# A change to a kernel

A Trainium2 kernel in raw Bass for eight cores. Each change is traced through the code before it is run; then its result is given, and at the end why.

## The inputs

From the reference program:

~~~python
kernel_name = 'mk_seq_postln_d1_jaxref_1024_0c76b8'
def setup_inputs(seed: int = 0):
    np.random.seed(seed)
    _w = jnp.asarray
    def _L0_attn_setup():
        import jax, jax.numpy as jnp
        import numpy as np
        B, S, D = (4, 2048, 1024)
        DK, DV = (1024, 1024)
        key = jax.random.key(seed)
        ks = jax.random.split(key, 5)
        x = jax.random.normal(ks[0], (B, S, D), dtype=jnp.float32)
        scale = 1.0 / np.sqrt(D)
        Wq = jax.random.normal(ks[1], (D, DK), dtype=jnp.float32) * scale
        Wk = jax.random.normal(ks[2], (D, DK), dtype=jnp.float32) * scale
        Wv = jax.random.normal(ks[3], (D, DV), dtype=jnp.float32) * scale
        Wo = jax.random.normal(ks[4], (DV, DV), dtype=jnp.float32) * (1.0 / np.sqrt(DV))
        return {'x': x, 'Wq': Wq, 'Wk': Wk, 'Wv': Wv, 'Wo': Wo}
    _L0_attn_in = _L0_attn_setup()
    def _L0_ffn_setup():
        import jax, jax.numpy as jnp
        import numpy as np
        EMBED_DIM = 1024
        HIDDEN_DIM = 4096
        NUM_EXPERTS = 8
        TOP_K = 2
        key = jax.random.key(seed)
        ks = jax.random.split(key, 4)
        std1 = float(np.sqrt(2.0 / EMBED_DIM))
        std2 = float(np.sqrt(2.0 / HIDDEN_DIM))
        x = jax.random.normal(ks[0], (1, 2048, EMBED_DIM), dtype=jnp.float32)
        w_router = jax.random.normal(ks[1], (EMBED_DIM, NUM_EXPERTS), dtype=jnp.float32) * 0.02
        w1 = jax.random.normal(ks[2], (NUM_EXPERTS, EMBED_DIM, HIDDEN_DIM), dtype=jnp.float32) * std1
        b1 = jnp.zeros((NUM_EXPERTS, HIDDEN_DIM), dtype=jnp.float32)
        w2 = jax.random.normal(ks[3], (NUM_EXPERTS, HIDDEN_DIM, EMBED_DIM), dtype=jnp.float32) * std2
        b2 = jnp.zeros((NUM_EXPERTS, EMBED_DIM), dtype=jnp.float32)
        return {'x': x, 'w_router': w_router, 'w1': w1, 'b1': b1, 'w2': w2, 'b2': b2}
    _L0_ffn_in = _L0_ffn_setup()
    _d = {
        "L0_attn_x": _L0_attn_in["x"],
        "L0_attn_Wq": _L0_attn_in["Wq"],
        "L0_attn_Wk": _L0_attn_in["Wk"],
        "L0_attn_Wv": _L0_attn_in["Wv"],
        "L0_attn_Wo": _L0_attn_in["Wo"],
        "L0_ffn_w_router": _L0_ffn_in["w_router"],
        "L0_ffn_w1": _L0_ffn_in["w1"],
        "L0_ffn_b1": _L0_ffn_in["b1"],
        "L0_ffn_w2": _L0_ffn_in["w2"],
        "L0_ffn_b2": _L0_ffn_in["b2"],
    }
    _x0 = _d["L0_attn_x"]
    _d["L0_attn_x"] = jax.random.normal(jax.random.fold_in(jax.random.key(seed), 1), (8, 4096, 1024), dtype=_x0.dtype)
    del _x0
    return _d
~~~

## The kernel

This version passes the check below. Parts that the changes do not touch are left out, as marked.

~~~python
import numpy as np
import ml_dtypes
import concourse.bass as bass
import concourse.mybir as mybir
from concourse.bass_utils import run_bass_kernel_spmd
F32 = mybir.dt.float32
BF16 = mybir.dt.bfloat16
U32 = mybir.dt.uint32
AF = mybir.ActivationFunctionType
ALU = mybir.AluOpType
AX = mybir.AxisListType
S = 4096
DM = 1024
DH = 4096
NE = 8
DC = DM // 128
HC = DH // 128
NT = S // 128
NG = NT // 2
NEG = -1.0e30
EPS = 1e-5
STAGES = [(12, 4), (8, 2), (7, 1)]
NS = sum(n for n, _ in STAGES)
NBIG = STAGES[0][0]
W2KEEP = 6
NW2D = HC - 4 * W2KEEP
CONV_FLIGHT = 3
def blocks_of(qt):
    return qt // 4 + 1
def blocks_before(qt):
    return sum(blocks_of(t) for t in range(qt))
def strips_of(g):
    return g // 2 + 1
def strips_before(g):
    return sum(strips_of(i) for i in range(g))
def build_nc():
    nc = bass.Bass("TRN2", target_bir_lowering=False)
    T, V, A, G, SP = nc.tensor, nc.vector, nc.scalar, nc.gpsimd, nc.sync
    def dram_in(name, shape):
        return nc.dram_tensor(name, shape, F32, kind="ExternalInput").ap()
    def dram(name, shape, dt):
        return nc.dram_tensor(name, shape, dt, kind="Internal").ap()
# ... lines 43 to 47 left out
    wr_h = dram_in("wr", [DM, NE])
    w1_h = dram_in("w1", [NE, DM, DH])
    b1_h = dram_in("b1", [NE, DH])
    w2_h = dram_in("w2", [NE, DH, DM])
    b2_h = dram_in("b2", [NE, DM])
    y_h = nc.dram_tensor("y", [S, DM], F32, kind="ExternalOutput").ap()
# ... lines 54 to 56 left out
    x1_h = dram("x1_dram", [S, DM], BF16)
    list_h = dram("places", [NE * S, 2], U32)
    og_h = dram("og", [2 * S, DM], BF16)
    f32 = np.float32
    ar = np.arange
    eye_c = nc.inline_tensor(np.eye(128, dtype=ml_dtypes.bfloat16), "eyec")
    eye8_c = nc.inline_tensor(np.eye(8, dtype=f32), "eye8c")
    tri_c = nc.inline_tensor(np.where(ar(128)[None, :] <= ar(128)[:, None], 0.0, NEG)
                             .astype(ml_dtypes.bfloat16), "tric")
    before_c = nc.inline_tensor(np.triu(np.ones((128, 128)), 1).astype(ml_dtypes.bfloat16), "beforec")
    ones_c = nc.inline_tensor(np.ones((128, 128), dtype=ml_dtypes.bfloat16), "onesc")
    sacc_c = nc.inline_tensor(np.tile(32.0 * ar(8), (128, 1)).astype(ml_dtypes.bfloat16), "saccc")
    none_c = nc.inline_tensor(np.full((128, 512), 1 << 24, dtype=np.uint32), "nonec")
    token = (128 * ar(NT)[None, :] + ar(128)[:, None])[:, :, None]
    tok_c = nc.inline_tensor(np.stack([np.broadcast_to(token, (128, NT, 2)),
                                       2 * token + ar(2)[None, None, :]], -1)
                             .reshape(128, NT * 4).astype(np.uint32), "tokc")
    rows = lambda v: np.tile(np.asarray(v, f32).reshape(1, -1), (128, 1))
    parts = [
# ... lines 76 to 83 left out
        ("e99", rows(ar(8) - 99.0)),
        ("p4", (128.0 * ar(4)[None, :] + ar(128)[:, None]).astype(f32)),
        ("p", ar(128)[:, None].astype(f32)),
        ("eps", np.full((128, 1), EPS, f32)),
        ("pw2", (128.0 * ar(4 * W2KEEP, HC)[None, :] + ar(128)[:, None]).astype(f32)),
        ("pw1", (ar(4)[:, None] + 512.0 * ar(8)[None, :]).reshape(1, 32) + 4.0 * ar(128)[:, None]),
    ]
    at, col = {}, 0
    for n, a in parts:
        at[n] = slice(col, col + a.shape[1])
        col += a.shape[1]
    cst_c = nc.inline_tensor(np.concatenate([a.astype(f32) for _, a in parts], 1), "cstc")
    def sem(name):
        return nc.alloc_semaphore(name)
    def sbt(name, shape, dt):
        return nc.alloc_sbuf_tensor(name, shape, dt)
# ... lines 100 to 102 left out
    before = sbt("before", [128, 128], BF16)
    ones = sbt("ones", [128, 128], BF16)
    cst = sbt("cst", [128, col], F32)
# ... lines 106 to 128 left out
    def attention_memory():
        with nc.sbuf_tensor("x_tm", [128, NT, DM], BF16) as x_tm, \
                nc.sbuf_tensor("xT", [128, 8, DC, 512], BF16) as xT, \
                nc.sbuf_tensor("wvo", [128, DC, DM], BF16) as wvo:
            def prep():
                with nc.sbuf_tensor("wa", [128, DC, DM], BF16) as wa, \
                        nc.sbuf_tensor("wkq", [128, 2 * DC, DM], BF16) as wkq:
                    return wa, wkq
            def loop():
                with nc.sbuf_tensor("row", [128, 3, S], BF16) as row, \
                        nc.sbuf_tensor("pT", [128, 2, 4, 256], BF16) as pT, \
                        nc.sbuf_tensor("uT", [128, DC, 256], BF16) as uT, \
                        nc.sbuf_tensor("xr32", [128, 2, DM], F32) as xr32, \
                        nc.sbuf_tensor("x1t", [128, 2, DM], BF16) as x1t, \
                        nc.sbuf_tensor("x1T", [128, 2, DC, 128], BF16) as x1T, \
                        nc.sbuf_tensor("gq_sb", [128, 2, DC, 256], BF16) as gq:
                    return row, pT, uT, xr32, x1t, x1T, gq
# ... lines 146 to 149 left out
    wk_raw, wqT = wkq[:, 0:DC, :], wkq[:, DC:2 * DC, :]
    def flat(ap):
        return ap.rearrange("p a b c -> p (a b c)")
    wv_raw = flat(xT[:, 2:4]).rearrange("p (a b) -> p a b", b=DM)
    wo_raw = flat(xT[:, 4:6]).rearrange("p (a b) -> p a b", b=DM)
# ... lines 155 to 160 left out
    def expert_memory():
        with nc.sbuf_tensor("hT", [128, HC, 512], BF16) as hT, \
                nc.sbuf_tensor("w1_sb", [128, 4, DC, 1024], BF16) as w1, \
                nc.sbuf_tensor("w2_sb", [128, 8, 4, DM], BF16) as w2, \
                nc.sbuf_tensor("idx", [128, NS, 4], U32) as idx, \
                nc.sbuf_tensor("lst", [128, NS, 4, 2], U32) as lst, \
                nc.sbuf_tensor("widx", [128, NS], U32) as widx, \
                nc.sbuf_tensor("w1idx", [128, NBIG, 4, DC], U32) as w1idx, \
                nc.sbuf_tensor("w2idx", [128, NS, NW2D], U32) as w2idx, \
                nc.sbuf_tensor("ohj", [128, NS, NE], F32) as ohj, \
                nc.sbuf_tensor("b1x", [128, HC, NE], F32) as b1x, \
                nc.sbuf_tensor("b1j", [128, 2, HC], F32) as b1j, \
                nc.sbuf_tensor("xr_sb", [128, 4, DM], BF16) as xr, \
                nc.sbuf_tensor("xgT", [128, DC, 512], BF16) as xgT, \
                nc.sbuf_tensor("orow", [128, 4, DM], BF16) as orow, \
                nc.sbuf_tensor("wT", [24, S], BF16) as wT:
            return hT, w1, w2, idx, lst, widx, w1idx, w2idx, ohj, b1x, b1j, xr, xgT, orow, wT
    (hT, w1, w2, idx, lst, widx, w1idx, w2idx, ohj, b1x, b1j, xr, xgT, orow, wT) = expert_memory()
    scratch = hT[:].rearrange("p a b -> p (a b)").bitcast(F32)
    scol = 0
    def cut(*shape):
        nonlocal scol
        n = int(np.prod(shape))
        ap = scratch[:, scol:scol + n]
        scol += n
        if len(shape) == 2:
            ap = ap.rearrange("p (a b) -> p a b", b=shape[1])
        return ap
    mt_n = cut(8)
    mt_T = cut(8, 32)
    mt_left = cut(8)
    mt_done = cut(8)
    mt_full = cut(8)
    mt_rest = cut(8)
    mt_m = cut(8, 16)
    mt_from = cut(8)
    mt_cnt = cut(8)
    mt_v = cut(32)
    mt_hi = cut(32)
    mt_lo = cut(32)
    mt_u = cut(32)
    mt_t = cut(32)
    mt_ge = cut(12, 32)
    mt_M = cut(12, 32)
    mt_base = cut(NS)
    mt_end = cut(NS)
    mt_e = cut(NS + 1)
    mt_oe = cut(12, 8)
    mt_idx = cut(NS, 4)
    mt_pen = cut(NS, 4)
    mt_same = cut(NS)
    mt_w = cut(NS)
    mt_w1 = cut(NBIG, 32)
    mt_w2 = cut(NS, NW2D)
    mt_w24 = cut(NT * 12).bitcast(BF16).rearrange("p (t e) -> p t e", e=24)
    NCB = 8
    c_x1 = w1[:].rearrange("p a b c -> p (a b c)").rearrange("p (a b) -> p a b", b=DM)
    cbuf = w2[:].rearrange("p a b c -> p (a b c)")
    c_ab = cbuf[:, 0:2 * NCB * DM].rearrange("p (a k b) -> p a k b", k=2, b=DM)
    c_y = cbuf[:, 2 * NCB * DM:2 * NCB * DM + 6 * DM].bitcast(F32).rearrange("p (a b) -> p a b", b=DM)
    c_d = cbuf[:, 2 * NCB * DM + 6 * DM:2 * NCB * DM + 6 * DM + 512].rearrange("p (a b) -> p a b", b=128)
    bS = nc.alloc_psum_tensor("bS", [128, 2, 512], F32)
    bT = nc.alloc_psum_tensor("bT", [128, 512], F32)
    bR = nc.alloc_psum_tensor("bR", [128, 512], F32)
    bU = nc.alloc_psum_tensor("bU", [128, 4, 512], F32)
# ... lines 226 to 230 left out
    def hidden_bank(k, c):
        b = c % 5 if c < HC - 3 else c - (HC - 3)
        return bH[b] if b < 3 else bU[:, 2 * (tiles_before[k] % 2) + b - 3, :]
    def hidden_before(k, c):
        if c < 3:
            return HC * (k - 1) + HC - 3 + c + 1 if k else 0
        if c < 5:
            return HC * (k - 1) + HC - 3 if k else 0
        return HC * k + (c - 5 if c < HC - 3 else c - 4) + 1
    def c_sum(t):
        return bS[:] if t % 3 == 2 else bU[:, 2 * (t % 3):2 * (t % 3) + 2, :]
    s_const = sem("consts_in")
    s_wr = sem("wr_in")
# ... lines 244 to 286 left out
    s_meta = sem("dve_big_slots_table")
    s_meta2 = sem("dve_slot_table")
    s_w24 = sem("dve_w24")
    s_wT = sem("pe_wT")
# ... lines 291 to 315 left out
    TR = ([("wq", c) for c in range(8)] + [("wk", c) for c in range(8)] +
          [("wv", c) for c in range(8)] + [("x", t) for t in range(NT)])
    MM = ([("a", c, h) for c in range(8) for h in range(2)] +
# ... lines 319 to 322 left out
    def copied(count, even):
        return (count + 1) // 2 if even else count // 2
    def tr_source(k):
        kind, c = k
        if kind == "x":
            return lambda d: x_tm[:, c, d * 128:(d + 1) * 128]
        src = {"wq": wa, "wk": wk_raw, "wv": wv_raw}[kind]
        return lambda d: src[:, c, d * 128:(d + 1) * 128]
    def tr_target(k):
        kind, c = k
        if kind == "x":
            return xT[:, c // 4, :, (c % 4) * 128:(c % 4 + 1) * 128]
        dst = {"wq": wqT, "wk": wkT, "wv": wvT}[kind]
        return dst[:, :, c * 128:(c + 1) * 128]
    def mm_target(k):
        kind, c, h = k
        if kind == "g":
            return gst[:, c % 4, h, :]
        return {"a": wa, "vo": wvo}[kind][:, c, h * 512:(h + 1) * 512]
    tiles = [m for n, m in STAGES for _ in range(n)]
    tiles_before = [sum(tiles[:i]) for i in range(NS + 1)]
    def pe_program():
        def transposes(k):
            i = tr_at[k]
            if i >= 4:
                T.wait_ge(s_trA if i % 2 == 0 else s_trV, copied(i - 3, i % 2 == 0))
            src = tr_source(k)
            for d in range(8):
                ins = T.transpose(bU16[:, i % 4, d * 128:(d + 1) * 128], src(d), eye[:])
            ins.then_inc(s_tr, 1)
        def product(k, left, right):
            i = mm_at[k]
            if i >= 2:
                T.wait_ge(s_mmA if i % 2 == 0 else s_mmV, copied(i - 1, i % 2 == 0))
            for d in range(DC):
                ins = T.matmul(bS[:, i % 2, :], left(d), right(d), start=(d == 0),
                               stop=(d == DC - 1))
            ins.then_inc(s_mm, 1)
        def all_copied(count):
            T.wait_ge(s_trA, copied(count, True))
            T.wait_ge(s_trV, copied(count, False))
        def all_products_out(count):
            T.wait_ge(s_mmA, copied(count, True))
            T.wait_ge(s_mmV, copied(count, False))
        T.wait_ge(s_const, 16 * 9)
        for c in range(HC):
            ins = T.transpose(bT[:, c * 8:(c + 1) * 8], b1raw[0:8, c * 128:(c + 1) * 128], eye8[:])
        ins.then_inc(s_b1, 1)
# ... lines 371 to 401 left out
        def scores(qt, first=0, last=8):
            if qt % 2 == 0 and first == 0:
                T.wait_ge(s_gq[(qt // 2) % 2], 16 * (qt // 4 + 1))
            for b in range(first, min(last, blocks_of(qt))):
# ... lines 406 to 447 left out
        def x1_transposes(qt):
            T.wait_ge(s_x1, qt + 1)
            if qt % 2 == 0:
                T.wait_ge(s_pos, qt // 2)
            else:
                T.wait_ge(s_R1a, qt)
            for d in range(DC):
                ins = T.transpose(bR16[:, d * 128:(d + 1) * 128],
                                  x1t[:, qt % 2, d * 128:(d + 1) * 128], eye[:])
            ins.then_inc(s_R1, 1)
        def logits(g):
            T.wait_ge(s_R1a, 2 * g + 2)
            for t in range(2):
                for d in range(DC):
                    ins = T.matmul(bR[:, t * 8:(t + 1) * 8], x1T[:, t, d, :], wr_sb[:, d, :],
                                   start=(d == 0), stop=(d == DC - 1))
            ins.then_inc(s_R2, 1)
        def ranks(g):
            T.wait_ge(s_sel, g + 1)
            for t in range(2):
                o = bR[:, 16 + t * 8:24 + t * 8]
                T.matmul(o, before[:], sel[:, t, :], start=True, stop=False)
                if t:
                    T.matmul(o, ones[:], sel[:, 0, :], start=False, stop=False)
                ins = T.matmul(o, ones[:], sacc[:], start=False, stop=True)
            ins.then_inc(s_R3, 1)
        def attention_out(g):
            T.wait_ge(s_Ua, g + 1)
            T.wait_ge(s_Uv, g + 1)
            for t in range(2):
                for h in range(2):
                    for d in range(DC):
                        ins = T.matmul(bU[:, 2 * t + h, :], uT[:, d, t * 128:(t + 1) * 128],
                                       wvo[:, d, h * 512:(h + 1) * 512], start=(d == 0),
                                       stop=(d == DC - 1))
                ins.then_inc(s_O, 1)
# ... lines 484 to 519 left out
        ins.then_inc(s_wT, 1)
        def rows_transposes(k, i):
            m = tiles_before[k] + i
            if i == 0:
                T.wait_ge(s_xr, 16 * tiles_before[k + 1])
            if m >= 1:
                T.wait_ge(s_Xv, m)
            for d in range(DC):
                ins = T.transpose(bX16[:, d * 128:(d + 1) * 128],
                                  xr[:, i, d * 128:(d + 1) * 128], eye[:])
            ins.then_inc(s_X, 1)
        def hidden(k):
            n = 128 * tiles[k]
            T.wait_ge(s_Xv, tiles_before[k + 1])
            for c in range(HC):
                i = HC * k + c
                if c % 8 == 0:
                    T.wait_ge(s_w1[c // 8], w1_count(k))
                if hidden_before(k, c):
                    T.wait_ge(s_gelu, hidden_before(k, c))
                if c == 3 and tiles_before[k] >= 2:
                    T.wait_ge(s_Fv, tiles_before[k] - 1)
                for d in range(DC):
                    ins = T.matmul(hidden_bank(k, c)[:, 0:n],
                                   w1[:, c // 8, d, (c % 8) * 128:(c % 8 + 1) * 128],
                                   xgT[:, d, 0:n], start=(d == 0), stop=(d == DC - 1))
                ins.then_inc(s_h, 1)
        def expert_out(k, i):
            m = tiles_before[k] + i
            if m >= 2:
                T.wait_ge(s_Fv, m - 1)
            for c in range(HC):
                if i == 0:
                    T.wait_ge(s_gelu, HC * k + max(c, HC - 4) + 1)
                    if c % 4 == 0:
                        T.wait_ge(s_w2[c // 4], 16 * (k + 1) * (1 if c // 4 < W2KEEP else 4))
                for h in range(2):
                    ins = T.matmul(bU[:, 2 * (m % 2) + h, :], hT[:, c, i * 128:(i + 1) * 128],
                                   w2[:, c // 4, c % 4, h * 512:(h + 1) * 512],
                                   start=(c == 0), stop=(c == HC - 1))
                if i == tiles[k] - 1 and c % 4 == 3 and c < HC - 1:
                    ins.then_inc(s_w2f, 1)
            ins.then_inc(s_F, 1)
        T.wait_ge(s_meta, 1)
        T.wait_ge(s_wTa, 1)
        for i in range(tiles[0]):
            rows_transposes(0, i)
        for k in range(NS):
            hidden(k)
            for i in range(tiles[k]):
                if k + 1 < NS and i < tiles[k + 1]:
                    rows_transposes(k + 1, i)
                expert_out(k, i)
        T.wait_ge(s_Fv, tiles_before[NS])
        for t in range(NT):
            if t % 8 == 0:
                T.wait_ge(s_cx[t // 8], 16)
            T.wait_ge(s_ca[t % NCB], 16 * (t // NCB + 1))
            T.wait_ge(s_cd, t + 1)
            if t >= 3:
                T.wait_ge(s_cy, t - 2)
            for h in range(2):
                o = c_sum(t)[:, h, :]
                hs = slice(h * 512, (h + 1) * 512)
                T.matmul(o, eye[:], c_x1[:, t, hs], start=True, stop=False)
                T.matmul(o, c_d[:, 2 * (t % 2), :], c_ab[:, t % NCB, 0, hs], start=False, stop=False)
# ... lines 586 to 588 left out
    def w1_count(k):
        return 16 * (DC * min(k + 1, NBIG) + max(0, k + 1 - NBIG))
    def dve_program():
        vv = 0
        def own(ins):
            nonlocal vv
            ins.then_inc(s_own, 1)
            vv += 1
            V.wait_ge(s_own, vv)
        V.wait_ge(s_const, 16 * 9)
        V.wait_ge(s_b1, 1)
        V.tensor_copy(out=b1T[:].rearrange("p a b -> p (a b)"), in_=bT[:, 0:HC * NE]).then_inc(s_b1v, 1)
        own(V.tensor_copy(out=b2cut[:, 0, :], in_=b2raw))
        own(V.tensor_sub(b2raw, b2raw, b2cut[:, 0, :]))
        own(V.tensor_copy(out=b2cut[:, 1, :], in_=b2raw))
        own(V.tensor_sub(b2raw, b2raw, b2cut[:, 1, :]))
        V.tensor_copy(out=b2cut[:, 2, :], in_=b2raw).then_inc(s_b2v, 1)
        def copy_transposes(k):
            i = tr_at[k]
            if i % 2 == 1:
                V.wait_ge(s_tr, i + 1)
                V.tensor_copy(out=tr_target(k),
                              in_=bU16[:, i % 4, :].rearrange("p (a b) -> p a b", b=128)
                              ).then_inc(s_trV, 1)
        def product_out(k):
            i = mm_at[k]
            if i % 2 == 1:
# ... lines 616 to 618 left out
                if k[0] != "g":
                    V.tensor_copy(out=mm_target(k), in_=bS[:, i % 2, :]).then_inc(s_mmV, 1)
                else:
                    if k[1] >= 4 and k[2] == 1:
                        V.wait_ge(s_gst[k[1] % 4], 32 * (k[1] // 4))
                    V.tensor_scalar_mul(mm_target(k), bS[:, i % 2, :], 1.0 / 32.0
# ... lines 625 to 654 left out
        def sum_out(g):
            V.wait_ge(s_PV, strips_before(g + 1))
            V.tensor_copy(out=uT[:, 4:8, :].rearrange("p a b -> p (a b)"),
                          in_=bU[:, 2:4, :].rearrange("p a b -> p (a b)")).then_inc(s_Uv, 1)
# ... lines 659 to 674 left out
        def positions(g):
            V.wait_ge(s_R3, g + 1)
            rk = bR[:, 16:32].rearrange("p (a b) -> p a b", b=8)
            V.tensor_tensor(out=tmp[:, :, 0, :], in0=oh[:, :, 0, :], in1=rk, op=ALU.mult)
            own(V.tensor_tensor(out=tmp[:, :, 1, :], in0=oh[:, :, 1, :], in1=rk, op=ALU.mult))
            own(V.tensor_reduce(out=posf[:], in_=tmp[:], axis=AX.X, op=ALU.add))
            own(V.tensor_copy(out=pos[:, 2 * g:2 * g + 2, :], in_=posf[:]))
            own(V.tensor_add(sacc[:], sacc[:], sel[:, 0, :]))
            V.tensor_add(sacc[:], sacc[:], sel[:, 1, :]).then_inc(s_pos, 1)
        def weights(g):
            V.wait_ge(s_p8, g + 1)
            own(V.tensor_reduce(out=sm[:, 0:2], in_=p8[:], axis=AX.X, op=ALU.add))
            own(V.reciprocal(sm[:, 2:4], sm[:, 0:2]))
            w = wts[:, 2 * g:2 * g + 2, :]
            own(V.tensor_tensor(out=w, in0=p8[:, :, 0:2],
                                in1=sm[:, 2:4].unsqueeze(2).to_broadcast([128, 2, 2]), op=ALU.mult))
            own(V.tensor_tensor(out=tmp[:].rearrange("p a b c -> p (a b) c"),
                                in0=oh[:].rearrange("p a b c -> p (a b) c"),
                                in1=w.rearrange("p a b -> p (a b)").unsqueeze(2)
                                .to_broadcast([128, 4, 8]), op=ALU.mult))
            own(V.tensor_add(w8[:, 2 * g:2 * g + 2, :], tmp[:, :, 0, :], tmp[:, :, 1, :]))
        def layer_norm(g):
            for t in range(2):
# ... lines 698 to 701 left out
                V.scalar_tensor_tensor(
                    out=xr32[:, t, :], in0=bU[:, 2 * t:2 * t + 2, :].rearrange("p a b -> p (a b)"),
                    scalar=sm[:, 0:1], in1=xr32[:, t, :], op0=ALU.mult,
                    op1=ALU.add).then_inc(s_Ov, 1)
                V.wait_ge(s_Ov, qt + 1)
                V.bn_stats(bst[:, t, 0:6], xr32[:, t, 0:512])
                own(V.bn_stats(bst[:, t, 6:12], xr32[:, t, 512:1024]))
                V.bn_aggr(mv[:, t, :], bst[:, t, :]).then_inc(s_var, 1)
            for t in range(2):
# ... lines 711 to 715 left out
                V.tensor_scalar(out=x1t[:, qt % 2, :], in0=xr32[:, t, :],
                                scalar1=mv[:, t, 0:1], scalar2=rstd[:, t, 1:2],
                                op0=ALU.subtract, op1=ALU.mult).then_inc(s_x1, 1)
        scores_out(0)
        scores_out(1)
        for i in range(4):
            V.wait_ge(s_gst[i], 32 * 2)
        for g in range(NG + 1):
# ... lines 724 to 737 left out
            if g < NG:
                layer_norm(g)
        def bc(ap, n):
            return ap.unsqueeze(1).to_broadcast([128, n, ap.shape[-1]])
        V.tensor_scalar(out=lst[:].rearrange("p a b c -> p (a b c)"),
                        in0=cst[:, 0:1].to_broadcast([128, NS * 8]), scalar1=0.0, scalar2=1.0e6,
                        op0=ALU.mult, op1=ALU.add)
        V.memset(xr[:, 3, :], 0.0)
        V.memset(mt_e[:, 0:1], -1.0)
        V.memset(mt_done, 0.0)
        V.wait_ge(s_cnt, 1)
        V.tensor_copy(out=mt_cnt, in_=bR[:, 0:8])
        own(V.tensor_tensor(out=mt_n, in0=bR[:, 0:8], in1=cst[:, at["base"]][:, 0:8],
                            op=ALU.subtract))
        own(V.tensor_tensor(out=mt_T, in0=mt_n.unsqueeze(2).to_broadcast([128, 8, 32]),
                            in1=bc(cst[:, at["thr"]], 8), op=ALU.is_ge))
        own(V.tensor_reduce(out=mt_left, in_=mt_T, axis=AX.X, op=ALU.add))
        def by_class(ap):
            return ap.rearrange("p (a b) -> p a b", b=8)
        j0 = 0
        for stage, (n, m) in enumerate(STAGES):
            ne = 8 * m
            js = slice(j0, j0 + n)
            v, hi, lo, u = mt_v[:, 0:ne], mt_hi[:, 0:ne], mt_lo[:, 0:ne], mt_u[:, 0:ne]
            ge, M = mt_ge[:, 0:n, 0:ne], mt_M[:, 0:n, 0:ne]
            if m > 1:
                mult = cst[:, at["m4" if m == 4 else "m2"]]
                mm = mt_m[:, :, 0:32 // m]
                own(V.tensor_tensor(out=mm, in0=mt_left.unsqueeze(2).to_broadcast([128, 8, 32 // m]),
                                    in1=bc(mult, 8), op=ALU.is_ge))
                own(V.tensor_reduce(out=mt_full, in_=mm, axis=AX.X, op=ALU.add))
                V.tensor_copy(out=v[:, 0:8], in_=mt_full)
                own(V.scalar_tensor_tensor(out=mt_rest, in0=mt_full, scalar=-float(m), in1=mt_left,
                                           op0=ALU.mult, op1=ALU.add))
                sizes = cst[:, at["size"]][:, 8 * (5 - m):32]
                own(V.tensor_tensor(out=by_class(v[:, 8:ne]), in0=bc(mt_rest, m - 1),
                                    in1=by_class(sizes), op=ALU.is_equal))
            else:
                own(V.tensor_copy(out=v, in_=mt_left))
            own(V.tensor_tensor_scan(out=hi, data0=cst[:, at["one"]][:, 0:ne], data1=v, initial=0.0,
                                     op0=ALU.mult, op1=ALU.add))
            V.scalar_tensor_tensor(out=mt_from, in0=mt_done, scalar=128.0,
                                   in1=cst[:, at["base"]][:, 0:8], op0=ALU.mult, op1=ALU.add)
            own(V.tensor_sub(lo, hi, v))
            V.tensor_copy(out=u[:, 0:8], in_=mt_from)
            if m > 1:
                V.scalar_tensor_tensor(out=by_class(u[:, 8:ne]), in0=bc(mt_full, m - 1),
                                       scalar=128.0 * m, in1=bc(mt_from, m - 1), op0=ALU.mult,
                                       op1=ALU.add)
            jj = cst[:, at["j"]][:, 0:n].unsqueeze(2).to_broadcast([128, n, ne])
            V.tensor_tensor(out=ge, in0=jj, in1=bc(lo, n), op=ALU.is_ge)
            own(V.tensor_tensor(out=M, in0=jj, in1=bc(hi, n), op=ALU.is_lt))
            V.scalar_tensor_tensor(out=u, in0=lo, scalar=-128.0 * m, in1=u, op0=ALU.mult,
                                   op1=ALU.add)
            own(V.tensor_tensor(out=M, in0=ge, in1=M, op=ALU.mult))
            V.tensor_reduce(out=ohj[:, js, :], in_=M.rearrange("p j (a e) -> p j e a", e=8),
                            axis=AX.X, op=ALU.add)
            own(V.tensor_tensor(out=ge, in0=M, in1=bc(u, n), op=ALU.mult))
            own(V.tensor_reduce(out=mt_base[:, js], in_=ge, axis=AX.X, op=ALU.add))
            oe = mt_oe[:, 0:n, :]
            own(V.tensor_tensor(out=oe, in0=ohj[:, js, :], in1=bc(cst[:, at["e99"]], n),
                                op=ALU.mult))
            es = slice(j0 + 1, j0 + n + 1)
            own(V.tensor_reduce(out=mt_e[:, es], in_=oe, axis=AX.X, op=ALU.add))
            own(V.tensor_scalar_add(mt_e[:, es], mt_e[:, es], 99.0))
            own(V.tensor_tensor(out=mt_same[:, js], in0=mt_e[:, es], in1=mt_e[:, js],
                                op=ALU.is_equal))
            V.tensor_scalar(out=mt_w[:, js], in0=mt_e[:, es], scalar1=128.0,
                            scalar2=cst[:, at["p"]], op0=ALU.mult, op1=ALU.add)
            own(V.tensor_scalar_mul(mt_same[:, js], mt_same[:, js], 1.0e6))
            own(V.tensor_add(mt_w[:, js], mt_w[:, js], mt_same[:, js]))
            V.tensor_copy(out=widx[:, js], in_=mt_w[:, js])
            w2j = mt_w2[:, js, :]
            own(V.scalar_tensor_tensor(
                out=w2j, in0=mt_e[:, es].unsqueeze(2).to_broadcast([128, n, NW2D]),
                scalar=float(DH), in1=bc(cst[:, at["pw2"]], n), op0=ALU.mult, op1=ALU.add))
            own(V.tensor_tensor(out=w2j, in0=w2j,
                                in1=mt_same[:, js].unsqueeze(2).to_broadcast([128, n, NW2D]),
                                op=ALU.add))
            V.tensor_copy(out=w2idx[:, js, :], in_=w2j)
            own(V.tensor_tensor(out=oe, in0=ohj[:, js, :], in1=bc(mt_cnt, n), op=ALU.mult))
            V.tensor_reduce(out=mt_end[:, js], in_=oe, axis=AX.X, op=ALU.add)
            own(V.scalar_tensor_tensor(out=mt_base[:, js], in0=cst[:, at["j"]][:, 0:n],
                                       scalar=128.0 * m, in1=mt_base[:, js], op0=ALU.mult,
                                       op1=ALU.add))
            ix, pen = mt_idx[:, js, 0:m], mt_pen[:, js, 0:m]
            own(V.tensor_tensor(out=ix, in0=mt_base[:, js].unsqueeze(2).to_broadcast([128, n, m]),
                                in1=bc(cst[:, at["p4"]][:, 0:m], n), op=ALU.add))
            own(V.tensor_tensor(out=pen, in0=ix,
                                in1=mt_end[:, js].unsqueeze(2).to_broadcast([128, n, m]),
                                op=ALU.is_ge))
            own(V.scalar_tensor_tensor(out=ix, in0=pen, scalar=1.0e6, in1=ix, op0=ALU.mult,
                                       op1=ALU.add))
            if stage == 0:
                V.tensor_copy(out=idx[:, js, 0:m], in_=ix)
                own(V.scalar_tensor_tensor(
                    out=mt_w1, in0=mt_e[:, es].unsqueeze(2).to_broadcast([128, n, 32]),
                    scalar=4096.0, in1=bc(cst[:, at["pw1"]], n), op0=ALU.mult, op1=ALU.add))
                own(V.tensor_tensor(out=mt_w1, in0=mt_w1,
                                    in1=mt_same[:, js].unsqueeze(2).to_broadcast([128, n, 32]),
                                    op=ALU.add))
                V.tensor_copy(out=w1idx[:].rearrange("p a b c -> p a (b c)"), in_=mt_w1
                              ).then_inc(s_meta, 1)
                V.tensor_copy(out=mt_w24.rearrange("p t (a e) -> p t a e", e=8),
                              in_=w8[:].unsqueeze(2).to_broadcast([128, NT, 3, 8])
                              ).then_inc(s_w24, 1)
            elif stage == 1:
                V.tensor_copy(out=idx[:, js, 0:m], in_=ix)
            else:
                V.tensor_copy(out=idx[:, js, 0:m], in_=ix).then_inc(s_meta2, 1)
            if stage < len(STAGES) - 1:
                t = mt_t[:, 0:ne]
                V.tensor_scalar_min(hi, hi, float(n))
                own(V.tensor_scalar_min(lo, lo, float(n)))
                own(V.tensor_sub(t, hi, lo))
                own(V.tensor_tensor(out=t, in0=t, in1=cst[:, at["size"]][:, 8 * (4 - m):32],
                                    op=ALU.mult))
                own(V.tensor_reduce(out=mt_rest, in_=t.rearrange("p (a b) -> p b a", b=8),
                                    axis=AX.X, op=ALU.add))
                V.tensor_sub(mt_left, mt_left, mt_rest)
                own(V.tensor_add(mt_done, mt_done, mt_rest))
            j0 += n
        def slot_bias(k):
            if k >= 1:
                V.wait_ge(s_b1j, k)
            own(V.tensor_tensor(out=b1x[:], in0=b1T[:],
                                in1=ohj[:, k, :].unsqueeze(1).to_broadcast([128, HC, 8]),
                                op=ALU.mult))
            if k >= 2:
                V.wait_ge(s_gelu, HC * (k - 1))
            V.tensor_reduce(out=b1j[:, k % 2, :], in_=b1x[:], axis=AX.X,
                            op=ALU.add).then_inc(s_b1j, 1)
        def rows_out(k, i):
            V.wait_ge(s_X, tiles_before[k] + i + 1)
            V.tensor_copy(out=xgT[:, :, i * 128:(i + 1) * 128],
                          in_=bX16.rearrange("p (a b) -> p a b", b=128)).then_inc(s_Xv, 1)
        def expert_rows(k, i):
            m = tiles_before[k] + i
            V.wait_ge(s_F, m + 1)
            if m >= 4:
                V.wait_ge(s_og[m % 4], 16 * (m // 4))
            V.tensor_copy(out=orow[:, m % 4, :],
                          in_=bU[:, 2 * (m % 2):2 * (m % 2) + 2, :].rearrange("p a b -> p (a b)")
                          ).then_inc(s_Fv, 1)
        slot_bias(0)
        for i in range(tiles[0]):
            rows_out(0, i)
        for k in range(NS):
            if k + 1 < NS:
                slot_bias(k + 1)
            for i in range(tiles[k]):
                if k + 1 < NS and i < tiles[k + 1]:
                    rows_out(k + 1, i)
                expert_rows(k, i)
        def c_stats(t):
            b = t % 2
            o = c_sum(t)
            V.wait_ge(s_C, t + 1)
            V.bn_stats(bst[:, b, 0:6], o[:, 0, :])
            own(V.bn_stats(bst[:, b, 6:12], o[:, 1, :]))
            V.bn_aggr(mv[:, b, :], bst[:, b, :]).then_inc(s_cvar, 1)
        def c_norm(t):
            b = t % 2
            V.wait_ge(s_crstd, t + 1)
            V.wait_ge(s_cvar, t + 1)
            if t >= 3:
                V.wait_ge(s_y[t % 3], 16 * (t // 3))
            V.tensor_scalar(out=c_y[:, t % 3, :], in0=c_sum(t).rearrange("p a b -> p (a b)"),
                            scalar1=mv[:, b, 0:1], scalar2=rstd[:, b, 1:2], op0=ALU.subtract,
                            op1=ALU.mult).then_inc(s_cy, 1)
        c_stats(0)
        for t in range(NT):
# ... lines 910 to 912 left out
    def act_program():
        def copy_transposes(k):
            i = tr_at[k]
            if i % 2 == 0:
                A.wait_ge(s_tr, i + 1)
                A.copy(out=tr_target(k),
                       in_=bU16[:, i % 4, :].rearrange("p (a b) -> p a b", b=128)
                       ).then_inc(s_trA, 1)
        def product_out(k):
            i = mm_at[k]
            if i % 2 == 0:
                A.wait_ge(s_mm, i + 1)
                if i == 16:
                    A.wait_ge(s_bo, 16 * 3)
                if k[0] != "g":
                    A.copy(out=mm_target(k), in_=bS[:, i % 2, :]).then_inc(s_mmA, 1)
                else:
                    if k[1] >= 4 and k[2] == 0:
                        A.wait_ge(s_gst[k[1] % 4], 32 * (k[1] // 4))
                    A.mul(mm_target(k), bS[:, i % 2, :], 1.0 / 32.0).then_inc(s_mmA, 1)
        def g_in(g):
            if g >= 2:
                A.wait_ge(s_S, blocks_before(2 * g - 2))
            A.dma_start(out=gq[:, g % 2], in_=g_h[g]).then_inc(s_gq[g % 2], 16)
# ... lines 937 to 953 left out
        def row_exp(qt):
            n = (qt + 1) * 128
            A.wait_ge(s_max, qt + 1)
            A.activation(out=row[:, qt % 3, 0:n], in_=row[:, qt % 3, 0:n], func=AF.Exp,
                         bias=nm[:, qt % 4:qt % 4 + 1],
                         accum_out=lsum[:, qt % 4:qt % 4 + 1]).then_inc(s_exp, 1)
# ... lines 960 to 972 left out
        def sum_out(g):
            A.wait_ge(s_PV, strips_before(g + 1))
            A.copy(out=uT[:, 0:4, :].rearrange("p a b -> p (a b)"),
                   in_=bU[:, 0:2, :].rearrange("p a b -> p (a b)")).then_inc(s_Ua, 1)
        def x1T_out(qt):
            A.wait_ge(s_R1, qt + 1)
            A.copy(out=x1T[:, qt % 2], in_=bR16.rearrange("p (a b) -> p a b", b=128)
                   ).then_inc(s_R1a, 1)
        def norms(g):
            for t in range(2):
                qt = 2 * g + t
                A.wait_ge(s_var, qt + 1)
                A.activation(out=rstd[:, t, 0:1], in_=mv[:, t, 1:2], func=AF.Ln,
                             bias=cst[:, at["eps"]]).then_inc(s_ln, 1)
                A.wait_ge(s_ln, qt + 1)
                A.activation(out=rstd[:, t, 1:2], in_=rstd[:, t, 0:1], func=AF.Exp,
                             scale=-0.5).then_inc(s_rstd, 1)
# ... lines 990 to 1038 left out
    def c_norm(t):
        b = t % 2
        A.wait_ge(s_cvar, t + 1)
        A.activation(out=rstd[:, b, 0:1], in_=mv[:, b, 1:2], func=AF.Ln,
                     bias=cst[:, at["eps"]]).then_inc(s_cln, 1)
        A.wait_ge(s_cln, t + 1)
        A.activation(out=rstd[:, b, 1:2], in_=rstd[:, b, 0:1], func=AF.Exp,
                     scale=-0.5).then_inc(s_crstd, 1)
    def pool_program():
# ... lines 1048 to 1058 left out
        def convert_w2(i):
            e, q = i // W2KEEP, i % W2KEEP
            if i >= CONV_FLIGHT:
                G.wait_ge(s_conv2[i % CONV_FLIGHT], 16 * (i // CONV_FLIGHT))
            G.dma_start(out=w2t[q][e * 128:(e + 1) * 128, :].rearrange("p (c d) -> p c d", d=DM),
                        in_=w2_h[e, q * 512:(q + 1) * 512, :].rearrange("(c p) d -> p c d", p=128)
                        ).then_inc(s_conv2[i % CONV_FLIGHT], 16)
        def convert_w1(i):
            e, q = i // 4, i % 4
            if i >= 2:
                G.wait_ge(s_conv1[i % 2], 16 * (i // 2))
            G.dma_start(out=w1t[q][e * 128:(e + 1) * 128, :].rearrange("p (c h) -> p c h", h=1024),
                        in_=w1_h[e][:, q * 1024:(q + 1) * 1024].rearrange("(c p) h -> p c h", p=128)
                        ).then_inc(s_conv1[i % 2], 16)
# ... lines 1073 to 1077 left out
        for g in range(NG):
# ... lines 1079 to 1082 left out
            for t in range(2):
                qt = 2 * g + t
                for k in range(2):
                    G.indirect_dma_start(
                        out=list_h, out_offset=bass.IndirectOffsetOnAxis(ap=pos[:, qt, k:k + 1], axis=0),
                        in_=tok[:, qt, k, :], in_offset=None).then_inc(s_place, 16)
        for i in range(CONV_FLIGHT):
            G.wait_ge(s_conv2[i], 16 * len(range(i, n_conv, CONV_FLIGHT)))
# ... lines 1091 to 1093 left out
        G.wait_ge(s_meta, 1)
        w1_rows = w1_h.rearrange("e d (q h) -> (e d q) h", q=4)
        last_place = G.to_reg(NE * S - 1)
        last_token = G.to_reg(S - 1)
        last_out = G.to_reg(2 * S - 1)
        last_w1 = G.to_reg(NE * DM * 4 - 1)
        w2_rows = w2_h.rearrange("e h d -> (e h) d")
        last_w2 = G.to_reg(NE * DH - 1)
        last_w = G.to_reg(NE * 128 - 1)
        def list_in(k):
            for i in range(tiles[k]):
                G.indirect_dma_start(
                    out=lst[:, k, i, :], out_offset=None, in_=list_h,
                    in_offset=bass.IndirectOffsetOnAxis(ap=idx[:, k, i:i + 1], axis=0),
                    bounds_check=last_place, oob_is_err=False).then_inc(s_lst[k % 2], 16)
        def rows_in(k):
            G.wait_ge(s_lst[k % 2], 16 * sum(tiles[q] for q in range(k % 2, k + 1, 2)))
            if k >= 1:
                G.wait_ge(s_X, tiles_before[k])
            for i in range(tiles[k]):
                G.indirect_dma_start(
                    out=xr[:, i, :], out_offset=None, in_=x1_h,
                    in_offset=bass.IndirectOffsetOnAxis(ap=lst[:, k, i, 0:1], axis=0),
                    bounds_check=last_token, oob_is_err=False).then_inc(s_xr, 16)
        def w1_in(k, q):
            if k >= 1:
                G.wait_ge(s_h, HC * (k - 1) + 8 * (q + 1))
            if k < NBIG:
                for c in range(DC):
                    G.indirect_dma_start(
                        out=w1[:, q, c, :], out_offset=None, in_=w1_rows,
                        in_offset=bass.IndirectOffsetOnAxis(ap=w1idx[:, k, q, c:c + 1], axis=0),
                        bounds_check=last_w1, oob_is_err=False).then_inc(s_w1[q], 16)
            else:
                G.indirect_dma_start(
                    out=w1[:, q].rearrange("p a b -> p (a b)"), out_offset=None, in_=w1t[q],
                    in_offset=bass.IndirectOffsetOnAxis(ap=widx[:, k:k + 1], axis=0),
                    bounds_check=last_w, oob_is_err=False).then_inc(s_w1[q], 16)
        def w2_in(k):
            for q in range(8):
                if k >= 1:
                    if q < 7:
                        G.wait_ge(s_w2f, 7 * (k - 1) + q + 1)
                    else:
                        G.wait_ge(s_F, tiles_before[k])
                if q >= W2KEEP:
                    for c in range(4):
                        n = 4 * (q - W2KEEP) + c
                        G.indirect_dma_start(
                            out=w2[:, q, c, :], out_offset=None, in_=w2_rows,
                            in_offset=bass.IndirectOffsetOnAxis(ap=w2idx[:, k, n:n + 1], axis=0),
                            bounds_check=last_w2, oob_is_err=False).then_inc(s_w2[q], 16)
                    continue
                G.indirect_dma_start(
                    out=w2[:, q].rearrange("p a b -> p (a b)"), out_offset=None, in_=w2t[q],
                    in_offset=bass.IndirectOffsetOnAxis(ap=widx[:, k:k + 1], axis=0),
                    bounds_check=last_w, oob_is_err=False).then_inc(s_w2[q], 16)
        def rows_back(k):
            for i in range(tiles[k]):
                m = tiles_before[k] + i
                G.wait_ge(s_Fv, m + 1)
                G.indirect_dma_start(
                    out=og_h, out_offset=bass.IndirectOffsetOnAxis(ap=lst[:, k, i, 1:2], axis=0),
                    in_=orow[:, m % 4, :], in_offset=None,
                    bounds_check=last_out, oob_is_err=False).then_inc(s_og[m % 4], 16)
        list_in(0)
        rows_in(0)
        for q in range(4):
            w1_in(0, q)
        list_in(1)
        done = 0
        for k in range(NS):
            if k == 1:
                G.wait_ge(s_meta2, 1)
            if k + 2 < NS:
                list_in(k + 2)
# ... lines 1170 to 1172 left out
            if k >= 1:
                rows_back(k - 1)
            if k + 1 == NBIG:
                for i in range(2):
                    G.wait_ge(s_conv1[i], 16 * 16)
            if k + 1 < NS:
                for q in range(4):
                    w1_in(k + 1, q)
            for i in range(done, min(32, 3 * (k + 1))):
                convert_w1(i)
            done = min(32, 3 * (k + 1))
        rows_back(NS - 1)
    def sp_program():
        for dst, src in ((eye, eye_c), (eye8, eye8_c), (tri, tri_c), (before, before_c),
                         (ones, ones_c), (sacc, sacc_c), (cst, cst_c)):
            SP.dma_start(out=dst[:], in_=src.ap()).then_inc(s_const, 16)
        SP.dma_start(out=tok[:].rearrange("p a b c -> p (a b c)"), in_=tok_c.ap()
                     ).then_inc(s_none, 16)
        SP.dma_start(out=list_h.rearrange("(p n) k -> p (n k)", p=128), in_=none_c.ap()
                     ).then_inc(s_none, 16)
        SP.dma_start(out=b1raw, in_=b1_h).then_inc(s_const, 16)
# ... lines 1194 to 1205 left out
        def x32_in(qt):
            if qt >= 2:
                SP.wait_ge(s_x1, qt - 1)
            SP.dma_start(out=xr32[:, qt % 2, :], in_=x_h[qt * 128:(qt + 1) * 128, :]
                         ).then_inc(s_x32[qt % 2], 16)
        def x1_out(qt):
            SP.wait_ge(s_x1, qt + 1)
            SP.dma_start(out=x1_h[qt * 128:(qt + 1) * 128, :], in_=x1t[:, qt % 2, :]
                         ).then_inc(s_x1o[qt % 2], 16)
# ... lines 1215 to 1217 left out
        for g in range(NG):
            for t in range(2):
                qt = 2 * g + t
                x1_out(qt)
                if qt + 2 < NT:
                    x32_in(qt + 2)
        SP.wait_ge(s_h, HC * NS)
        for i in range(4):
            SP.dma_start(out=c_x1[:, 8 * i:8 * i + 8, :], in_=x1_h[1024 * i:1024 * i + 1024, :]
# ... lines 1227 to 1230 left out
        def c_in(t):
            b = t % NCB
            if t >= NCB:
                SP.wait_ge(s_C, t - NCB + 1)
            SP.dma_start(out=c_ab[:, b], in_=og_h[t * 256:(t + 1) * 256, :]
                         .rearrange("(p k) d -> p k d", k=2)).then_inc(s_ca[b], 16)
# ... lines 1237 to 1252 left out
def kernel(L0_attn_x, L0_attn_Wq, L0_attn_Wk, L0_attn_Wv, L0_attn_Wo,
           L0_ffn_w_router, L0_ffn_w1, L0_ffn_b1, L0_ffn_w2, L0_ffn_b2):
    B = L0_attn_x.shape[0]
# ... lines 1256 to 1275 left out
~~~

## The check

Each version is built for the chip and then run in the instruction-level simulator with its race detector on. The run must end, and the outputs must be finite and agree with the reference within bounds. A version can fail by a data race, a semaphore race, a deadlock, NaN or inf, wrong values, a read of memory that it has not written, or a refusal by the build. The simulator fills memory that was never written with NaN and refuses most reads of bytes that still belong to an earlier tile.

## Change 1, to the kernel above

~~~diff
--- before.py
+++ after.py
@@ -22,6 +22,10 @@
 STAGES = [(12, 4), (8, 2), (7, 1)]
 NS = sum(n for n, _ in STAGES)
 NBIG = STAGES[0][0]
+ORDER = list(range(NBIG))
+for _i in range(4):
+    ORDER += [NBIG + 8 + _i, NBIG + 2 * _i, NBIG + 2 * _i + 1]
+ORDER += list(range(NBIG + 12, NS))
 W2KEEP = 6
 NW2D = HC - 4 * W2KEEP
 CONV_FLIGHT = 3
@@ -210,6 +214,7 @@
     mt_pen = cut(NS, 4)
     mt_same = cut(NS)
     mt_w = cut(NS)
+    mt_x = cut(NS - NBIG + 1)
     mt_w1 = cut(NBIG, 32)
     mt_w2 = cut(NS, NW2D)
     mt_w24 = cut(NT * 12).bitcast(BF16).rearrange("p (t e) -> p t e", e=24)
@@ -339,7 +344,11 @@
         if kind == "g":
             return gst[:, c % 4, h, :]
         return {"a": wa, "vo": wvo}[kind][:, c, h * 512:(h + 1) * 512]
-    tiles = [m for n, m in STAGES for _ in range(n)]
+    tiles = [[m for n, m in STAGES for _ in range(n)][j] for j in ORDER]
+    def rows_beside(k, i):
+        if k + 1 == NS:
+            return range(0)
+        return range(i, tiles[k + 1] if i == tiles[k] - 1 else min(i + 1, tiles[k + 1]))
     tiles_before = [sum(tiles[:i]) for i in range(NS + 1)]
     def pe_program():
         def transposes(k):
@@ -567,8 +576,8 @@
         for k in range(NS):
             hidden(k)
             for i in range(tiles[k]):
-                if k + 1 < NS and i < tiles[k + 1]:
-                    rows_transposes(k + 1, i)
+                for j in rows_beside(k, i):
+                    rows_transposes(k + 1, j)
                 expert_out(k, i)
         T.wait_ge(s_Fv, tiles_before[NS])
         for t in range(NT):
@@ -754,6 +763,22 @@
         own(V.tensor_reduce(out=mt_left, in_=mt_T, axis=AX.X, op=ALU.add))
         def by_class(ap):
             return ap.rearrange("p (a b) -> p a b", b=8)
+        def weight_rows(ks, e, e_before):
+            n = ks.stop - ks.start
+            own(V.tensor_tensor(out=mt_same[:, ks], in0=e, in1=e_before, op=ALU.is_equal))
+            V.tensor_scalar(out=mt_w[:, ks], in0=e, scalar1=128.0, scalar2=cst[:, at["p"]],
+                            op0=ALU.mult, op1=ALU.add)
+            own(V.tensor_scalar_mul(mt_same[:, ks], mt_same[:, ks], 1.0e6))
+            own(V.tensor_add(mt_w[:, ks], mt_w[:, ks], mt_same[:, ks]))
+            V.tensor_copy(out=widx[:, ks], in_=mt_w[:, ks])
+            w2j = mt_w2[:, ks, :]
+            own(V.scalar_tensor_tensor(
+                out=w2j, in0=e.unsqueeze(2).to_broadcast([128, n, NW2D]),
+                scalar=float(DH), in1=bc(cst[:, at["pw2"]], n), op0=ALU.mult, op1=ALU.add))
+            own(V.tensor_tensor(out=w2j, in0=w2j,
+                                in1=mt_same[:, ks].unsqueeze(2).to_broadcast([128, n, NW2D]),
+                                op=ALU.add))
+            return V.tensor_copy(out=w2idx[:, ks, :], in_=w2j)
         j0 = 0
         for stage, (n, m) in enumerate(STAGES):
             ne = 8 * m
@@ -800,21 +825,8 @@
             es = slice(j0 + 1, j0 + n + 1)
             own(V.tensor_reduce(out=mt_e[:, es], in_=oe, axis=AX.X, op=ALU.add))
             own(V.tensor_scalar_add(mt_e[:, es], mt_e[:, es], 99.0))
-            own(V.tensor_tensor(out=mt_same[:, js], in0=mt_e[:, es], in1=mt_e[:, js],
-                                op=ALU.is_equal))
-            V.tensor_scalar(out=mt_w[:, js], in0=mt_e[:, es], scalar1=128.0,
-                            scalar2=cst[:, at["p"]], op0=ALU.mult, op1=ALU.add)
-            own(V.tensor_scalar_mul(mt_same[:, js], mt_same[:, js], 1.0e6))
-            own(V.tensor_add(mt_w[:, js], mt_w[:, js], mt_same[:, js]))
-            V.tensor_copy(out=widx[:, js], in_=mt_w[:, js])
-            w2j = mt_w2[:, js, :]
-            own(V.scalar_tensor_tensor(
-                out=w2j, in0=mt_e[:, es].unsqueeze(2).to_broadcast([128, n, NW2D]),
-                scalar=float(DH), in1=bc(cst[:, at["pw2"]], n), op0=ALU.mult, op1=ALU.add))
-            own(V.tensor_tensor(out=w2j, in0=w2j,
-                                in1=mt_same[:, js].unsqueeze(2).to_broadcast([128, n, NW2D]),
-                                op=ALU.add))
-            V.tensor_copy(out=w2idx[:, js, :], in_=w2j)
+            if stage == 0:
+                weight_rows(js, mt_e[:, es], mt_e[:, js])
             own(V.tensor_tensor(out=oe, in0=ohj[:, js, :], in1=bc(mt_cnt, n), op=ALU.mult))
             V.tensor_reduce(out=mt_end[:, js], in_=oe, axis=AX.X, op=ALU.add)
             own(V.scalar_tensor_tensor(out=mt_base[:, js], in0=cst[:, at["j"]][:, 0:n],
@@ -844,7 +856,14 @@
             elif stage == 1:
                 V.tensor_copy(out=idx[:, js, 0:m], in_=ix)
             else:
-                V.tensor_copy(out=idx[:, js, 0:m], in_=ix).then_inc(s_meta2, 1)
+                V.tensor_copy(out=idx[:, js, 0:m], in_=ix)
+                V.tensor_copy(out=mt_x[:, 0:1], in_=mt_e[:, NBIG:NBIG + 1])
+                x3 = mt_x[:, 1:13].rearrange("p (a b) -> p a b", b=3)
+                V.tensor_copy(out=x3[:, :, 0], in_=mt_e[:, NBIG + 9:NBIG + 13])
+                V.tensor_copy(out=x3[:, :, 1:3], in_=mt_e[:, NBIG + 1:NBIG + 9]
+                              .rearrange("p (a b) -> p a b", b=2))
+                own(V.tensor_copy(out=mt_x[:, 13:16], in_=mt_e[:, NBIG + 13:NS + 1]))
+                weight_rows(slice(NBIG, NS), mt_x[:, 1:16], mt_x[:, 0:15]).then_inc(s_meta2, 1)
             if stage < len(STAGES) - 1:
                 t = mt_t[:, 0:ne]
                 V.tensor_scalar_min(hi, hi, float(n))
@@ -861,7 +880,7 @@
             if k >= 1:
                 V.wait_ge(s_b1j, k)
             own(V.tensor_tensor(out=b1x[:], in0=b1T[:],
-                                in1=ohj[:, k, :].unsqueeze(1).to_broadcast([128, HC, 8]),
+                                in1=ohj[:, ORDER[k], :].unsqueeze(1).to_broadcast([128, HC, 8]),
                                 op=ALU.mult))
             if k >= 2:
                 V.wait_ge(s_gelu, HC * (k - 1))
@@ -886,8 +905,8 @@
             if k + 1 < NS:
                 slot_bias(k + 1)
             for i in range(tiles[k]):
-                if k + 1 < NS and i < tiles[k + 1]:
-                    rows_out(k + 1, i)
+                for j in rows_beside(k, i):
+                    rows_out(k + 1, j)
                 expert_rows(k, i)
         def c_stats(t):
             b = t % 2
@@ -1103,8 +1122,8 @@
         def list_in(k):
             for i in range(tiles[k]):
                 G.indirect_dma_start(
-                    out=lst[:, k, i, :], out_offset=None, in_=list_h,
-                    in_offset=bass.IndirectOffsetOnAxis(ap=idx[:, k, i:i + 1], axis=0),
+                    out=lst[:, ORDER[k], i, :], out_offset=None, in_=list_h,
+                    in_offset=bass.IndirectOffsetOnAxis(ap=idx[:, ORDER[k], i:i + 1], axis=0),
                     bounds_check=last_place, oob_is_err=False).then_inc(s_lst[k % 2], 16)
         def rows_in(k):
             G.wait_ge(s_lst[k % 2], 16 * sum(tiles[q] for q in range(k % 2, k + 1, 2)))
@@ -1113,7 +1132,7 @@
             for i in range(tiles[k]):
                 G.indirect_dma_start(
                     out=xr[:, i, :], out_offset=None, in_=x1_h,
-                    in_offset=bass.IndirectOffsetOnAxis(ap=lst[:, k, i, 0:1], axis=0),
+                    in_offset=bass.IndirectOffsetOnAxis(ap=lst[:, ORDER[k], i, 0:1], axis=0),
                     bounds_check=last_token, oob_is_err=False).then_inc(s_xr, 16)
         def w1_in(k, q):
             if k >= 1:
@@ -1153,7 +1172,7 @@
                 m = tiles_before[k] + i
                 G.wait_ge(s_Fv, m + 1)
                 G.indirect_dma_start(
-                    out=og_h, out_offset=bass.IndirectOffsetOnAxis(ap=lst[:, k, i, 1:2], axis=0),
+                    out=og_h, out_offset=bass.IndirectOffsetOnAxis(ap=lst[:, ORDER[k], i, 1:2], axis=0),
                     in_=orow[:, m % 4, :], in_offset=None,
                     bounds_check=last_out, oob_is_err=False).then_inc(s_og[m % 4], 16)
         list_in(0)
~~~

### Trace

1. Hunks, in order.
- `ORDER`: a module-level execution order for 27 slots.
- `mt_x = cut(NS - NBIG + 1)`: 16 f32 columns of scratch inside hT.
- `tiles` is permuted by `ORDER`; `rows_beside` is new; `tiles_before` follows.
- PE main loop: `rows_transposes(k + 1, j)` over `rows_beside` (bX16, s_X, s_Xv, xr).
- `weight_rows` holds the removed mt_same, mt_w, widx and w2idx code; it is called in stage 0 and once at the end of stage 2, where s_meta2 moves to its last copy.
- `slot_bias` reads `ohj[:, ORDER[k], :]`.
- DVE loop: `rows_out` over `rows_beside`.
- Pool: `lst` and `idx` are indexed by `ORDER[k]` in list_in, rows_in and rows_back.

2. ORDER by hand. NBIG = 12, NS = 27. It starts 0..11. The loop adds 20,12,13, then 21,14,15, then 22,16,17, then 23,18,19. The tail `range(24, 27)` adds 24,25,26. The count is 12+12+3 = 27 with each slot once. Slots 12..19 have 2 tiles and 20..26 have 1, so `tiles` is twelve 4s, then 1,2,2 four times, then 1,1,1. The sum is 48+20+3 = 71, as before (48+16+7). `tiles_before[NS]` is therefore unchanged.

3. Scratch. The cuts come to 440 (through mt_cnt), 600 after the five 32s, 1368 after ge and M, 1450 after base/end/e, 1546, 1762 after idx and pen, 1816 after same and w, 1832 with mt_x, 2216, 2432, then 2816 with mt_w24. hT holds 32*512 bf16 = 8192 f32 columns, so this fits.

4. rows_beside. For 4→4, i=0..3 gives one j each, ending in range(3,4). For 4→1 (k=11): range(0,1), then range(1,1), range(2,1), range(3,1), all empty after the first. For 1→2 (k=12): i=0 is the last i, so range(0,2), both tiles. For 2→2: j=0, then j=1. For 2→1 (k=14): j=0, then empty. For k=26: range(0). Every next slot's tile appears exactly once and ascending, and PE and DVE call the same function. The old guard `i < tiles[k + 1]` would have dropped row 1 in the 1→2 case.

5. Can two transposes in a row at k=12 lock up? tiles_before[13] = 49. PE does rows_transposes(13,0), m=49, waiting s_Xv >= 49, then (13,1), m=50, waiting s_Xv >= 50. DVE does `rows_out(13,0)`, waiting s_X >= 50, raising s_Xv to 50, then `rows_out(13,1)`, waiting s_X >= 51. Both come before `expert_rows(12,0)`, and PE puts both before `expert_out(12,0)`. The chain moves. Before it, DVE runs slot_bias(13), which waits `s_gelu` at HC*12, slot 11's gelus; these do not depend on slot 12. bX16 is written again only after s_Xv, and xgT is written only after s_X, which PE raises after hidden(12) has read xgT; the PE page states that matmuls complete in program order.

6. Are bU parities still guarded with a 1-tile slot in the middle? hidden(13): tiles_before = 49, parity 1, so banks 2 and 3; at c=3 it waits s_Fv >= 48, the copy of tile 47, the last user of that parity. Tile 48 used parity 0. expert_out(13,0), m=49, waits s_Fv >= 48 and the gelus through chunk HC-4; the last three chunks use bH. expert_out(13,1), m=50, waits s_Fv >= 49, so tile 48 has been copied. hidden(14): tiles_before = 51, parity 1, waits s_Fv >= 50, tile 49. In general, hidden(k) needs tile tb-2 out, and the wait tb-1 says exactly that, whatever the slot sizes.

7. Can `orow` hang? expert_rows at m waits s_og[m%4] >= 16*(m//4), the store of tile m-4. No slot exceeds 4 tiles, so m-4 lies in an earlier slot, at most k-1, and Pool issues `rows_back(k - 1)` in iteration k. Its printed waits there need s_Fv of slot k-1 only. w2_in(k) needs s_F through tiles_before[k], and w1_in(k+1) needs s_h of slot k. None needs expert_rows(k). Lines 1170 to 1172, presumably the calls to rows_in and w2_in, are left out; rows_in(k+1) needs s_X of slot k's rows, made during PE iteration k-1.

8. Which arrays are by slot and which by position? idx, lst and ohj are written by slot (`js`) and now read with ORDER. widx and w2idx are read with `k` in w1_in and w2_in, so they must be in execution order. For k < 12 ORDER is the identity, and stage 0 fills 0:12, so w1idx[:, k] is right too.
Stage 2: mt_e[j+1] is slot j's expert. mt_x[0] = mt_e[12], slot 11. x3[:, a, 0] = mt_e[21+a], slot 20+a. x3[:, a, 1:3] = mt_e[13+2a], mt_e[14+2a], slots 12+2a and 13+2a. mt_x[13:16] = mt_e[25:28], slots 24 to 26. So mt_x[1:16] equals ORDER[12:], and mt_x[0:15] is the predecessor in execution. Columns 12..26 of widx and w2idx are covered: 15 wide. The shapes [128,4] and [128,4,2] agree on both sides.

9. Is skipping a load still right? mt_same adds 1e6 when the expert equals the one executed just before, so the resident weights are the right ones. An empty slot has e = 99, giving 99*128, out of bounds and skipped; the next real expert differs from 99 and loads. An empty slot's output rows stay at lst = 1.0e6 and are not stored. No case uses the wrong weights for a stored row.

10. DVE hazards in the new code. The page on VectorE says program order does not make a read-after-write safe. mt_e was closed with `own`. The three copies into mt_x carry no increment, but the fourth is inside `own`, whose wait precedes the first read; the three earlier ones are separated from that read by a completed later instruction on the same in-order engine. Within weight_rows the mt_w write is followed by `own` on mt_same before `own` on mt_w. The removed stage-1 code leaves mt_same unread there: its only other reader is mt_w1, in stage 0, after weight_rows. `oe` rewritten after the add of 99 had its reader closed by `own`. All operands start at partition 0 and are f32 in SBUF.

11. Does s_meta2 still cover what Pool reads? Pool waits at k == 1, before `list_in(3)`. The first use of idx beyond column 11 is list_in(12) at k=10, ORDER[12] = 20. The increment is on the w2idx copy, after idx for stages 1 and 2 (several `own` waits lie between) and widx. At k=0 Pool may read widx[:, 0] while DVE writes columns 12 onward: different bytes. Does the move let gelu overwrite scratch in hT early? hidden(0) waits s_Xv >= 4, and DVE's rows_out follows the whole table and an `own` in slot_bias(0), so the last read of mt_w2 is earlier.

12. s_lst. rows_in(k) waits for the same-parity sum. At iteration k, list_in(k+2) raises parity k%2, whose previous wait, rows_in(k), belongs to the iteration before. At k=12 and k=14 the sums use the permuted tiles on both sides. s_xr likewise uses tiles_before. The gelu lines in act_program are left out; the verdict does not guess at them.

13. Weighing. No fault appears in the printed lines. The riskiest new access is the second transpose and copy at a 1→2 step, closed by `s_Xv, m` on PE and the matching order in `rows_beside` on DVE. The next riskiest is widx by position, closed by the mt_x order in step 8. The unseen ACT code is the remaining doubt. The forecast is a pass.

Verdict before the run: it passes the check (chance of passing: 88 in 100).

### Result

The version passed the check. It also gave the right result on a Trainium2 chip.

## Why change 1 passed

A near version deadlocked:

~~~text
DeadlockException: Deadlock detected!
simulate(): machine quiescent with 5 timeline(s) still parked — deadlock:
  Core 0: PE waits for DVE, DVE waits for PE.
  Core 0: PE is stuck at I-14947 (EventSemaphore, just before kernel.py:548): dve_xgT_out (Sem174) is 50 and must be >= 51. DVE I-23682 (TensorCopy, kernel.py:887) would add 1, but comes 1 instruction after I-23681, where DVE is stuck; 16 more instructions would add to it.
[cut]
~~~

From that version to this one:

~~~diff
--- before.py
+++ after.py
@@ -346,4 +346,8 @@
         return {"a": wa, "vo": wvo}[kind][:, c, h * 512:(h + 1) * 512]
     tiles = [[m for n, m in STAGES for _ in range(n)][j] for j in ORDER]
+    def rows_beside(k, i):
+        if k + 1 == NS:
+            return range(0)
+        return range(i, tiles[k + 1] if i == tiles[k] - 1 else min(i + 1, tiles[k + 1]))
     tiles_before = [sum(tiles[:i]) for i in range(NS + 1)]
     def pe_program():
@@ -573,6 +577,6 @@
             hidden(k)
             for i in range(tiles[k]):
-                if k + 1 < NS and i < tiles[k + 1]:
-                    rows_transposes(k + 1, i)
+                for j in rows_beside(k, i):
+                    rows_transposes(k + 1, j)
                 expert_out(k, i)
         T.wait_ge(s_Fv, tiles_before[NS])
@@ -902,6 +906,6 @@
                 slot_bias(k + 1)
             for i in range(tiles[k]):
-                if k + 1 < NS and i < tiles[k + 1]:
-                    rows_out(k + 1, i)
+                for j in rows_beside(k, i):
+                    rows_out(k + 1, j)
                 expert_rows(k, i)
         def c_stats(t):
~~~

The place most easily broken is a one-tile slot followed by a two-tile slot, new because `ORDER` puts slot 20 before slot 12. At k = 12 the outer loop has one trip, and `rows_beside(12, 0)` returns `range(0, 2)`, since `i == tiles[k] - 1` extends the range to `tiles[k + 1]`. PE and DVE both take their rows from it, so the rows that bring s_X and s_Xv to 51 need nothing that PE issues after the `T.wait_ge(s_Xv, tiles_before[k + 1])` of `hidden(13)`.

In the near version the guard `i < tiles[k + 1]` gave only row 0 there. With tiles_before[13] = 49, s_Xv stopped at 50, and PE waited for 51: the message says "is 50 and must be >= 51". The TensorCopy that would add 1 is likely `rows_out(14, 0)`, blocked by its wait for s_X >= 52 while PE had raised 50. Four one-to-two steps drop four of the 71 rows, leaving 67; 50 were done, so 17 remained, as the message counts (one plus 16).

In the kernel before the change, tile counts only fell, 4, 2, 1, so the guard never dropped a row. The rule comes from the code: every row that a PE wait for s_Xv counts must be issued by PE before that wait. The other indices also hold: `mt_x` lists experts in execution order, which `widx[:, k:k + 1]` needs.

The trace in hindsight. The forecast was right. Steps 4 and 5 decided it: step 4 saw that the old guard "would have dropped row 1 in the 1→2 case", and step 5 counted s_Xv to 50 and on to the second copy. Step 10 is false where it says "All operands start at partition 0 and are f32 in SBUF": `weight_rows` writes `widx` and `w2idx`, both declared U32; nothing turns on it. Step 8 is false for `lst` where it says that it is written by `js`: DVE fills all of `lst` at once and `list_in` writes it at `ORDER[k]`; its readers use `ORDER[k]` too, so the conclusion stands. Steps 7 and 12 place the `rows_in` and `w2_in` calls in lines left out, so they rest partly on a guess. The simulator run and the chip result settle that doubt and the one about the unseen ACT code for this version.

To carry over. When work items are reordered so that a smaller one can precede a larger one, check loops that issue the next item's parts inside the current item's trips: every part that the next wait counts must still be issued, on both engines.
